# A change to a kernel

A Trainium2 kernel in Tile for eight cores. Each change is traced through the code before it is run; then its result is given, and at the end why.

## The inputs

From the reference program:

~~~python
kernel_name = 'mk_early_fusion_d1_tok_img512_r4_610bca'
~~~

The reference program's inputs, by name, type and shape, before any split over the cores:

~~~text
x: bfloat16 [64, 3, 96, 96]
txt: bfloat16 [64, 77, 128]
L0_tok_W_main: bfloat16 [64, 768]
L0_tok_b_main: bfloat16 [64]
L0_tok_W_sx: bfloat16 [16, 768]
L0_tok_b_sx: bfloat16 [16]
L0_tok_W_sy: bfloat16 [16, 768]
L0_tok_b_sy: bfloat16 [16]
L0_tok_ln_g: bfloat16 [128]
L0_tok_ln_b: bfloat16 [128]
L0_attn_Wq: bfloat16 [128, 512]
L0_attn_Wkv: bfloat16 [128, 1024]
L0_attn_Wo: bfloat16 [512, 128]
L0_attn_bo: bfloat16 [128]
L0_ffn_gate_w: bfloat16 [16, 128]
L0_ffn_expert_bias: bfloat16 [16]
L0_ffn_shared_gate_up: bfloat16 [256, 128]
L0_ffn_shared_down: bfloat16 [128, 128]
L0_ffn_expert_gate_up: bfloat16 [16, 256, 128]
L0_ffn_expert_down: bfloat16 [16, 128, 128]
~~~

## The kernel

This version passes the check below.

~~~python
from concourse import mybir
import concourse.bass as bass
ALU = mybir.AluOpType
ACT = mybir.ActivationFunctionType
BF = mybir.dt.bfloat16
HF = mybir.dt.float16
F32 = mybir.dt.float32
AX = mybir.AxisListType
CORES = ("core_a", "core_b", "hbm")
S = 113
NI = 36
NT = 77
H4 = 4 * S
EPS = 1e-5
def input_shard_spec():
    return {"x": (CORES, None, None, None), "txt": (CORES, None, None)}
def kernel(tc, ins, outs):
    nc = tc.nc
    V, A, P, T = nc.vector, nc.scalar, nc.gpsimd, nc.tensor
    out = outs[0]
    ET = mybir.EngineType
    with tc.sbuf_pool(name="cst", bufs=1) as cst, tc.sbuf_pool(name="wk", bufs=2) as wk, \
            tc.psum_pool(name="ps", bufs=1) as ps, \
            tc.manual_schedule(engines={ET.PE, ET.Activation, ET.DVE, ET.Pool}):
        mm = lambda shape, dt, name: ps.tile(shape, dt, name=name, tag="mm", bufs=2)
        pair = lambda tag, name, rows=128: ps.tile([rows, 2, 512], F32, name=name, tag=tag)
        idf = cst.tile([128, 128], F32, name="idf")
        P.memset(idf[:], 0.0)
        P.affine_select(out=idf[:], in_=idf[:], compare_op=ALU.not_equal, fill=1.0, base=0,
                        pattern=[[-1, 128]], channel_multiplier=1)
        xs = cst.tile([96, 3, 8, 96], BF, name="xs")
        xsrc = ins["x"].rearrange("b c (h p) w -> c h b (p w)", p=8)
        xeng = [nc.sync, nc.scalar, nc.sync]
        txs = cst.tile([NT, 8, 128], BF, name="txs")
        wst = cst.tile([128, 48, 16], BF, name="wst")
        om = cst.tile([128, 128], BF, name="om")
        V.memset(om[:], 1.0 / 128)
        wsr = cst.tile([128, 48, 16], BF, name="wsr")
        mk1 = cst.tile([128, 1], F32, name="mk1")
        mk2 = cst.tile([128, 1], F32, name="mk2")
        for c in range(3):
            dst = xs[:, c].rearrange("q p w -> q (p w)")
            xeng[c].dma_start(out=dst, in_=xsrc[c])
        nc.scalar.dma_start(out=txs[:], in_=ins["txt"].rearrange("b s d -> (b s) d").rearrange("(p j) d -> p j d", j=8))
        A.preload_act_table_set("natural_log_exp_and_others")
        wsx = ins["L0_tok_W_sx"].rearrange("o (c x) -> o c x", x=16)
        wsy = ins["L0_tok_W_sy"].rearrange("o (c x) -> o c x", x=16)
        nc.sync.dma_start(out=wst[0:64], in_=ins["L0_tok_W_main"].rearrange("o (c x) -> o c x", x=16))
        P.dma_start(out=wst[96:128], in_=wsy.unsqueeze(0).to_broadcast([2, 16, 48, 16]))
        P.dma_start(out=wsr[64:96], in_=wsx.unsqueeze(0).to_broadcast([2, 16, 48, 16]))
        P.memset(mk1[:], 1.0)
        P.memset(mk2[:], 1.0)
        P.affine_select(out=mk1[:], in_=mk1[:], compare_op=ALU.is_ge, fill=0.0, base=79, pattern=[[0, 1]], channel_multiplier=-1)
        P.affine_select(out=mk2[:], in_=mk2[:], compare_op=ALU.is_ge, fill=0.0, base=-80, pattern=[[0, 1]], channel_multiplier=1)
        wq = cst.tile([128, 512], BF, name="wq")
        wkv = cst.tile([128, 1024], BF, name="wkv")
        wo = cst.tile([128, 4, 128], BF, name="wo")
        nc.sync.dma_start(out=wkv[:], in_=ins["L0_attn_Wkv"][:, :])
        nc.sync.dma_start(out=wq[:], in_=ins["L0_attn_Wq"][:, :])
        vecb = cst.tile([128, 4], BF, name="vecb")
        col = lambda n: ins[n].rearrange("(o u) -> o u", u=1)
        P.dma_start(out=vecb[0:64, 0:1], in_=col("L0_tok_b_main"))
        P.dma_start(out=vecb[64:96, 0:1], in_=col("L0_tok_b_sx").unsqueeze(0).to_broadcast([2, 16, 1]))
        P.dma_start(out=vecb[96:128, 0:1], in_=col("L0_tok_b_sy").unsqueeze(0).to_broadcast([2, 16, 1]))
        P.dma_start(out=vecb[:, 1:2], in_=col("L0_tok_ln_g"))
        P.dma_start(out=vecb[:, 2:3], in_=col("L0_tok_ln_b"))
        P.dma_start(out=vecb[:, 3:4], in_=col("L0_attn_bo"))
        nc.sync.dma_start(out=wo[:], in_=ins["L0_attn_Wo"].rearrange("(c p) d -> p c d", p=128))
        ebias = cst.tile([S, 16], BF, name="ebias")
        nc.sync.dma_start(out=ebias[:], in_=ins["L0_ffn_expert_bias"].rearrange("(u e) -> u e", u=1).to_broadcast([S, 16]))
        gwT = cst.tile([128, 1, 16], BF, name="gwT")
        guT = cst.tile([128, 1, 17 * 256], BF, name="guT")
        dnT = cst.tile([128, 1, 17 * 128], BF, name="dnT")
        nc.sync.dma_start_transpose(out=gwT[:], in_=ins["L0_ffn_gate_w"][:, :])
        nc.sync.dma_start_transpose(out=guT[:, :, 4096:4352], in_=ins["L0_ffn_shared_gate_up"][:, :])
        nc.sync.dma_start_transpose(out=dnT[:, :, 2048:2176], in_=ins["L0_ffn_shared_down"][:, :])
        nc.sync.dma_start_transpose(out=guT[:, :, 0:4096], in_=ins["L0_ffn_expert_gate_up"].rearrange("e f d -> (e f) d"))
        nc.sync.dma_start_transpose(out=dnT[:, :, 0:2048], in_=ins["L0_ffn_expert_down"].rearrange("e f d -> (e f) d"))
        selfW = cst.tile([128, 3, 2, 128], BF, name="selfW")
        nX = cst.tile([128, 3, 2, 64], BF, name="nX")
        nY = cst.tile([128, 3, 64], BF, name="nY")
        idb = cst.tile([128, 128], BF, name="idb")
        cm = cst.tile([128, 128], BF, name="cm")
        epsc = cst.tile([128, 1], F32, name="epsc")
        V.memset(epsc[:], EPS)
        V.memset(selfW[:, :, :, 96:128], 0.0)
        V.memset(nX[:, :, :, 16:48], 0.0)
        V.memset(nY[:, :, 16:48], 0.0)
        V.tensor_copy(idb[:], idf[:])
        V.tensor_scalar(cm[:], idf[:], -1.0 / 128, None, ALU.add)
        hT = cst.tile([128, 8, S], HF, name="hT")
        hnT = cst.tile([128, 8, S], HF, name="hnT")
        h2T = cst.tile([128, 8, S], HF, name="h2T")
        xnT = cst.tile([128, 8, S], HF, name="xnT")
        qT = cst.tile([128, 4, 8, S], HF, name="qT")
        kT = cst.tile([128, 4, 8, S], HF, name="kT")
        oT = cst.tile([128, 4, 8, S], BF, name="oT")
        XT = cst.tile([128, 3, 2, 288], BF, name="XT")
        vsb = cst.tile([S, 8, 8, 65], HF, name="vsb")
        idh = cst.tile([128, 128], HF, name="idh")
        sel = cst.tile([128, 4, S], BF, name="sel")
        sel4 = cst.tile([128, 4], BF, name="sel4")
        nmz = [cst.tile([S, 2, 64], BF, name="nmz%d" % i) for i in range(2)]
        vec = cst.tile([128, 4], F32, name="vec")
        gcm = cst.tile([128, 128], HF, name="gcm")
        wrm = pair("o", "wrm")
        def warm(n):
            for _ in range(n):
                T.matmul(wrm[:, 0, 0:128], om[:], om[:], start=True, stop=True)
        warm(24)
        xps = []
        for c in range(3):
            xr = wk.tile([96, 6, 8, 16], BF, name="xr", tag="xr", bufs=3)
            V.tensor_copy(xr[:].rearrange("p w y x -> p y w x"), xs[:, c].rearrange("p y (w x) -> p y w x", x=16))
            xp = ps.tile([128, 6, 12, 8], BF, name="xp", tag=("s1", "s2", "mm")[c], bufs=2 if c == 2 else 1)
            for w in range(6):
                T.transpose(xp[:, w].rearrange("p a b -> p (a b)"), xr[:, w].rearrange("p y x -> p (y x)"), idb[0:96, 0:96])
            dst = XT[:, c].rearrange("p s (b h w) -> p s w h b", w=6, h=6)
            src = xp[:].rearrange("p w (h s) b -> p s w h b", s=2)
            xps.append((dst, src))
            warm(2)
        tp = mm([128, 8, 78], BF, "tp")
        for b in range(8):
            T.transpose(tp[:, b, 0:NT], txs[:, b, :], idb[0:NT, 0:NT])
        for c in range(2):
            A.activation(xps[c][0][:, 1], xps[c][1][:, 1], ACT.Copy)
            V.tensor_copy(xps[c][0][:, 0], xps[c][1][:, 0])
        txT = cst.tile([128, 616], HF, name="txT")
        V.tensor_copy(txT[:].rearrange("p (r j) -> p j r", j=8), tp[:, :, 0:NT])
        V.tensor_scalar(wst[64:96, :, 8:16], wsr[64:96, :, 0:8], mk1[64:96], None, ALU.mult)
        V.tensor_scalar(wst[64:96, :, 0:8], wsr[64:96, :, 8:16], mk2[64:96], None, ALU.mult)
        A.activation(xps[2][0][:, 1], xps[2][1][:, 1], ACT.Copy)
        V.tensor_copy(xps[2][0][:, 0], xps[2][1][:, 0])
        wt = mm([128, 3, 2, 128], BF, "wt")
        warm(2)
        for k in range(6):
            T.transpose(wt[:, k // 2, k % 2, :], wst[:, k * 8:(k + 1) * 8, :].rearrange("p a b -> p (a b)"), idb[:])
        A.activation(selfW[:, :, :, 0:96], wt[:, :, :, 0:96], ACT.Copy)
        V.tensor_copy(selfW[:, :, 1, 96:112], wt[:, :, 0, 96:112])
        V.tensor_copy(selfW[:, :, 0, 112:128], wt[:, :, 1, 112:128])
        V.tensor_copy(nX[:, :, :, 0:16], wt[:, :, :, 80:96])
        V.tensor_copy(nX[:, :, :, 48:64], wt[:, :, :, 64:80])
        V.tensor_copy(nY[:, :, 0:16], wt[:, :, 1, 96:112])
        V.tensor_copy(nY[:, :, 48:64], wt[:, :, 0, 112:128])
        P.tensor_copy(vec[:], vecb[:])
        P.tensor_scalar(gcm[:], cm[:], vec[:, 1:2], None, ALU.mult)
        P.memset(vsb[:, :, :, 64:65], 1.0)
        P.tensor_tensor(sel4[:], idf[:, 0:4], idf[:, 64:68], ALU.add)
        P.tensor_copy(sel[:], sel4[:].unsqueeze(2).to_broadcast([128, 4, S]))
        for i in range(2):
            P.memset(nmz[i][:], 0.0)
        P.tensor_copy(idh[:], idf[:])
        sel16 = cst.tile([16, 4, 128], BF, name="sel16")
        P.tensor_copy(sel16[:], idf[0:16, 0:4].unsqueeze(2).to_broadcast([16, 4, 128]))
        P.tensor_copy(hT[:, :, NI:S], txT[:].rearrange("p (b s) -> p b s", b=8))
        cent = pair("s1", "cent")
        for hf in range(2):
            T.matmul(cent[:, hf, 0:308], cm[:], txT[:, hf * 308:hf * 308 + 308], start=True, stop=True)
        sqt = wk.tile([128, 2, 308], BF, name="sqt", bufs=1)
        A.activation(sqt[:], cent[:, :, 0:308], ACT.Square)
        tok = mm([128, 512], F32, "tok")
        k = 0
        for c in range(3):
            for s in range(2):
                T.matmul(tok[:, 0:288], selfW[:, c, s, :], XT[:, c, s, :], start=(k == 0), stop=False, skip_group_check=True)
                k += 1
        vart = pair("s2", "vart")
        for hf in range(2):
            T.matmul(vart[:, hf, 0:308], om[:], sqt[:, hf, :], start=True, stop=True)
        rst = wk.tile([128, 2, 308], F32, name="rst", bufs=1)
        A.activation(rst[:], vart[:, :, 0:308], ACT.Ln, bias=epsc[:])
        A.activation(rst[:], rst[:], ACT.Exp, scale=-0.5)
        tx = tok[:, 0:288].rearrange("p (r w) -> p r w", w=6)
        ty = tok[:, 0:288].rearrange("p (b r) -> p b r", b=8)
        for c in range(3):
            xx = XT[:, c].rearrange("p s (r w) -> p s r w", w=6)
            xy = XT[:, c].rearrange("p s (b r) -> p s b r", b=8)
            T.matmul(tx[64:96, :, 0:5], nX[:, c, 0, 0:32], xx[:, 0, :, 1:6], start=False, stop=False, skip_group_check=True)
            T.matmul(ty[96:128, :, 0:30], nY[:, c, 0:32], xy[:, 0, :, 6:36], start=False, stop=False, skip_group_check=True)
            T.matmul(tx[64:96, :, 1:6], nX[:, c, 0, 32:64], xx[:, 0, :, 0:5], start=False, stop=False, skip_group_check=True)
            T.matmul(ty[96:128, :, 6:36], nY[:, c, 32:64], xy[:, 1, :, 0:30], start=False, stop=False, skip_group_check=True)
            T.matmul(tx[64:96, :, 0:5], nX[:, c, 1, 0:32], xx[:, 1, :, 1:6], start=False, stop=False, skip_group_check=True)
            T.matmul(tx[64:96, :, 1:6], nX[:, c, 1, 32:64], xx[:, 1, :, 0:5], start=False, stop=(c == 2), skip_group_check=True)
        tokb = wk.tile([128, 288], HF, name="tokb", bufs=1)
        A.activation(tokb[:], tok[:, 0:288], ACT.Identity, bias=vec[:, 0:1])
        V.tensor_tensor(hnT[:, :, NI:S].rearrange("p (a b) s -> p a b s", a=2),
                        cent[:, :, 0:308].rearrange("p a (b s) -> p a b s", b=4),
                        rst[:].rearrange("p a (b s) -> p a b s", b=4), ALU.mult)
        tags = ("o", "s1", "s2")
        qk_n = [0]
        def qk_txt(c, isq):
            w, dstT = (wq, qT) if isq else (wkv, kT)
            pp = pair(tags[qk_n[0] % 3], "qk")
            qk_n[0] += 1
            for hf in range(2):
                T.matmul(pp[:, hf, 0:308], w[:, c * 128:(c + 1) * 128], hnT[:, hf * 4:hf * 4 + 4, NI:S], start=True, stop=True)
            return (dstT[:, c, :, NI:S].rearrange("p (a b) s -> p a b s", a=2), pp[:, :, 0:308].rearrange("p a (b s) -> p a b s", b=4), isq)
        def qk_img(c2, isq):
            w, dstT = (wq, qT) if isq else (wkv, kT)
            pp = pair(tags[qk_n[0] % 3], "qk")
            qk_n[0] += 1
            for k in range(2):
                c = c2 * 2 + k
                T.matmul(pp[:, k, 0:288], w[:, c * 128:(c + 1) * 128], hnT[:, :, 0:NI], start=True, stop=True)
            return (dstT[:, c2 * 2:c2 * 2 + 2, :, 0:NI], pp[:, :, 0:288].rearrange("p a (b s) -> p a b s", b=8), isq)
        def ev(o, i, isq, act):
            if act:
                A.activation(o, i, ACT.Copy, scale=0.125 if isq else 1.0)
            elif isq:
                V.tensor_scalar(o, i, 0.125, None, ALU.mult)
            else:
                V.tensor_copy(o, i)
        cen1 = mm([128, 512], F32, "cen1")
        T.matmul(cen1[:, 0:288], cm[:], tokb[:], start=True, stop=True)
        sq1 = wk.tile([128, 288], BF, name="sq1", bufs=1)
        A.activation(sq1[:], cen1[:, 0:288], ACT.Square)
        ev(*qk_txt(0, True), False)
        var1 = mm([128, 512], F32, "var1")
        T.matmul(var1[:, 0:288], om[:], sq1[:], start=True, stop=True)
        rs1 = wk.tile([128, 288], F32, name="rs1", bufs=1)
        A.activation(rs1[:], var1[:, 0:288], ACT.Ln, bias=epsc[:])
        A.activation(rs1[:], rs1[:], ACT.Exp, scale=-0.5)
        ev(*qk_txt(0, False), False)
        t1 = wk.tile([128, 288], HF, name="t1", bufs=1)
        q1 = qk_txt(1, True)
        V.tensor_tensor(t1[:], cen1[:, 0:288], rs1[:], ALU.mult)
        ev(*q1, True)
        P.tensor_scalar(hT[:, :, 0:NI], t1[:].rearrange("p (b r) -> p b r", b=8), vec[:, 1:2], vec[:, 2:3], ALU.mult, ALU.add)
        cbp = mm([128, 4], F32, "cbp")
        T.matmul(cbp[:, 0:1], cm[:], vecb[:, 2:3], start=True, stop=True)
        cbv = cst.tile([128, 1], F32, name="cbv")
        V.tensor_copy(cbv[:], cbp[:, 0:1])
        cen2 = mm([128, 512], F32, "cen2")
        T.matmul(cen2[:, 0:288], gcm[:], t1[:], start=True, stop=True)
        sq2 = wk.tile([128, 288], BF, name="sq2", bufs=1)
        A.activation(sq2[:], cen2[:, 0:288], ACT.Square, bias=cbv[:])
        ev(*qk_txt(1, False), False)
        var2 = mm([128, 512], F32, "var2")
        T.matmul(var2[:, 0:288], om[:], sq2[:], start=True, stop=True)
        rs2 = wk.tile([128, 288], F32, name="rs2", bufs=1)
        A.activation(rs2[:], var2[:, 0:288], ACT.Ln, bias=epsc[:])
        A.activation(rs2[:], rs2[:], ACT.Exp, scale=-0.5)
        ev(*qk_txt(2, True), False)
        q2 = qk_txt(2, False)
        V.scalar_tensor_tensor(hnT[:, :, 0:NI], cen2[:, 0:288].rearrange("p (b r) -> p b r", b=8), cbv[:],
                               rs2[:].rearrange("p (b r) -> p b r", b=8), ALU.add, ALU.mult)
        ev(*q2, True)
        ev(*qk_txt(3, True), True)
        ev(*qk_txt(3, False), False)
        for c2 in range(2):
            ev(*qk_img(c2, True), True)
            ev(*qk_img(c2, False), False)
        gdr = [nc.dram_tensor("gdr%d" % i, [16, H4], BF) for i in range(2)]
        Gb = [cst.tile([128, 16, H4], BF, name="Gb%d" % i) for i in range(2)]
        st = {}
        def do_v(b):
            vp = mm([S, 512], F32, "vp")
            T.matmul(vp[:], hnT[:, b, :], wkv[:, 512:1024], start=True, stop=True)
            A.activation(vsb[:, b, :, 0:64], vp[:].rearrange("p (h d) -> p h d", h=8), ACT.Copy)
        def do_s1(b):
            s1 = pair("s1", "s1", S)
            for c in range(4):
                for p in range(2):
                    r = slice(p * 64, p * 64 + 64)
                    T.matmul(s1[:, p, c * S:(c + 1) * S], qT[r, c, b, :], kT[r, c, b, :], start=True, stop=True)
            V.tensor_reduce(nmz[b % 2][:, :, 0:4], s1[:, :, 0:H4].rearrange("p a (c k) -> p a c k", c=4), AX.X, ALU.max, negate=True)
        def do_s2(b):
            s2 = pair("s2", "s2", S)
            for c in range(4):
                for p in range(2):
                    r = slice(p * 64, p * 64 + 64)
                    T.matmul(s2[:, p, c * S:(c + 1) * S], kT[r, c, b, :], qT[r, c, b, :], start=(c == 0), stop=False, skip_group_check=True)
            for c in range(4):
                for p in range(2):
                    r = slice(p * 64, p * 64 + 64)
                    T.matmul(s2[:, p, c * S:(c + 1) * S], sel[r, c, :], st["nms", b][r, :], start=False, stop=(c == 3), skip_group_check=True)
            pt = wk.tile([S, 2, H4], HF, name="pt", tag="pt", bufs=3)
            A.activation(pt[:], s2[:, :, 0:H4], ACT.Exp)
            st["pt", b] = pt
        def do_pv(b):
            o = pair("o", "o", S)
            pt = st["pt", b]
            for c in range(4):
                for p in range(2):
                    T.matmul(o[:, p, c * 65:(c + 1) * 65], pt[:, p, c * S:(c + 1) * S], vsb[:, b, 2 * c + p, :], start=True, stop=True)
            ov = o[:, :, 0:260].rearrange("p a (c d) -> p a c d", c=4)
            rc = wk.tile([S, 2, 4], F32, name="rc", tag="rc")
            V.reciprocal(rc[:], ov[:, :, :, 64])
            on = wk.tile([S, 4, 2, 64], BF, name="on", tag="on")
            V.tensor_tensor(on[:].rearrange("q c p d -> q p c d"), ov[:, :, :, 0:64],
                            rc[:].unsqueeze(3).to_broadcast([S, 2, 4, 64]), ALU.mult)
            st["on", b] = on
        def do_tr(t):
            tr = mm([128, 5, 114], BF, "tr")
            if 0 <= t - 3 < 8:
                for c in range(4):
                    T.transpose(tr[:, c, 0:S], st["on", t - 3][:, c].rearrange("p a d -> p (a d)"), idb[0:S, 0:S])
            if t < 8:
                T.transpose(tr[:, 4, 0:S], nmz[t % 2][:].rearrange("q a z -> q (a z)"), idb[0:S, 0:S])
                nms = wk.tile([128, S], BF, name="nms", tag="nms")
                V.tensor_copy(nms[:], tr[:, 4, 0:S])
                st["nms", t] = nms
            if 0 <= t - 3 < 8:
                A.activation(oT[:, :, t - 3, :], tr[:, 0:4, 0:S], ACT.Copy)
        alloc = lambda tag, name: ps.tile([128, 512], F32, name=name, tag=tag, bufs=2 if tag == "mm" else 1)
        class Group:
            def __init__(self, b0, nb):
                self.bs, self.n, self.nb = slice(b0, b0 + nb), nb * S, nb
                self.id = b0
            def flat(self, t):
                return t[:, self.bs, :].rearrange("p b s -> p (b s)")
            def wo(self, tag):
                self.ap = alloc(tag, "ap_")
                for c in range(4):
                    T.matmul(self.ap[:, 0:self.n], wo[:, c, :], oT[:, c, self.bs, :].rearrange("p b s -> p (b s)"), start=(c == 0), stop=(c == 3))
            def h2(self):
                V.scalar_tensor_tensor(self.flat(h2T), self.ap[:, 0:self.n], vec[:, 3:4], self.flat(hT), ALU.add, ALU.add)
            def cen(self, tag):
                self.ce = alloc(tag, "cen")
                T.matmul(self.ce[:, 0:self.n], cm[:], self.flat(h2T), start=True, stop=True)
            def sq(self):
                self.s = wk.tile([128, self.n], BF, name="sq", tag="sq%d" % self.id, bufs=1)
                A.activation(self.s[:], self.ce[:, 0:self.n], ACT.Square)
            def var(self, tag):
                self.va = alloc(tag, "var")
                T.matmul(self.va[:, 0:self.n], om[:], self.s[:], start=True, stop=True)
            def rs(self):
                self.r = wk.tile([128, self.n], F32, name="rs", tag="rs%d" % self.id, bufs=1)
                A.activation(self.r[:], self.va[:, 0:self.n], ACT.Ln, bias=epsc[:])
                A.activation(self.r[:], self.r[:], ACT.Exp, scale=-0.5)
            def xn(self):
                V.tensor_tensor(self.flat(xnT), self.ce[:, 0:self.n], self.r[:], ALU.mult)
        class Route:
            def __init__(self, hf):
                self.hf = hf
            def logits(self, tag):
                self.lg = alloc(tag, "lg")
                self.lv = self.lg[0:S, 0:64].rearrange("p (j e) -> p j e", j=4)
                for j in range(4):
                    T.matmul(self.lv[:, j, :], xnT[:, self.hf * 4 + j, :], gwT[:, 0, :], start=True, stop=True)
            def sig(self):
                self.af = wk.tile([S, 4, 16], F32, name="af")
                A.activation(self.af[:], self.lv, ACT.Exp, scale=-1.0)
                A.activation(self.af[:], self.af[:], ACT.Ln, bias=1.0)
                A.activation(self.af[:], self.af[:], ACT.Exp, scale=-1.0)
            def pick(self):
                af = self.af
                rsc = wk.tile([S, 4, 16], F32, name="rsc")
                V.tensor_tensor(rsc[:], af[:], ebias[:].unsqueeze(1).to_broadcast([S, 4, 16]), ALU.add)
                m8 = wk.tile([S, 4, 8], F32, name="m8")
                for j in range(4):
                    V.max(m8[:, j, :], rsc[:, j, :])
                gt = wk.tile([S, 4, 16], F32, name="gt")
                V.tensor_tensor(gt[:], rsc[:], m8[:, :, 2:3].to_broadcast([S, 4, 16]), ALU.is_ge)
                self.gt = gt
            def weigh(self):
                gt = self.gt
                V.tensor_tensor(gt[:], gt[:], self.af[:], ALU.mult)
                gs = wk.tile([S, 4], F32, name="gs")
                V.tensor_reduce(gs[:], gt[:], AX.X, ALU.add)
                V.tensor_scalar(gs[:], gs[:], 1e-9, None, ALU.add)
                gr = wk.tile([S, 4], F32, name="gr")
                V.reciprocal(gr[:], gs[:])
                self.gb = wk.tile([S, 4, 16], BF, name="gb")
                V.tensor_tensor(self.gb[:], gt[:], gr[:].unsqueeze(2).to_broadcast([S, 4, 16]), ALU.mult)
            def spread(self):
                gtp = mm([16, 4, 114], BF, "gtp")
                for j in range(4):
                    T.transpose(gtp[:, j, 0:S], self.gb[:, j, :], idb[0:S, 0:S])
                gts = wk.tile([16, H4], BF, name="gts")
                V.tensor_copy(gts[:].rearrange("p (j s) -> p j s", j=4), gtp[:, :, 0:S])
                self.gts = gts
                nc.sync.dma_start(out=gdr[self.hf][:, :], in_=gts[:])
                for q4 in range(0 if self.hf else 1, 4):
                    nc.sync.dma_start(out=Gb[self.hf][:, q4 * 4:q4 * 4 + 4, :],
                                      in_=gdr[self.hf][q4 * 4:q4 * 4 + 4, :].unsqueeze(0).to_broadcast([128, 4, H4]))
        def do_ot(b):
            tr = mm([128, 4, 114], BF, "tr")
            for c in range(4):
                T.transpose(tr[:, c, 0:S], st["on", b][:, c].rearrange("p a d -> p (a d)"), idb[0:S, 0:S])
            A.activation(oT[:, :, b, :], tr[:, 0:4, 0:S], ACT.Copy)
        gA, g1, g2 = Group(0, 4), Group(4, 3), Group(7, 1)
        rA, rB = Route(0), Route(1)
        do_s1(0)
        do_v(0)
        do_v(1)
        for t in range(8):
            if 0 <= t - 2 < 8:
                do_pv(t - 2)
            if t + 2 < 8:
                do_v(t + 2)
            do_tr(t)
            if t + 1 < 8:
                do_s1(t + 1)
            do_s2(t)
            if t == 6:
                gA.wo("mm")
        gA.h2()
        gA.cen("s1")
        do_pv(6)
        gA.sq()
        do_ot(5)
        gA.var("mm")
        gA.rs()
        do_pv(7)
        do_ot(6)
        gA.xn()
        do_ot(7)
        g1.wo("s2")
        g2.wo("o")
        rA.logits("s1")
        rA.sig()
        g1.h2()
        g1.cen("s2")
        g2.h2()
        g2.cen("o")
        g1.sq()
        rA.pick()
        g1.var("s1")
        g2.sq()
        g1.rs()
        g2.var("mm")
        g2.rs()
        rA.weigh()
        rA.spread()
        g1.xn()
        g2.xn()
        rB.logits("mm")
        rB.sig()
        every = [cst.tile([S, 8, 512], BF, name="every%d" % i) for i in range(2)]
        mine = [cst.tile([S, 512], BF, name="mine%d" % i) for i in range(2)]
        cyc = ("s1", "s2", "o")
        flat = lambda t, hf: t[:, hf * 4:hf * 4 + 4, :].rearrange("p b s -> p (b s)")
        steps = [[(0, 16), (1, 16)]] + [[(hf, e), (hf, e + 1)] for hf in range(2) for e in range(0, 16, 2)]
        accs = []
        xgs, hms = {}, {}
        npair = [0]
        def nextpair(name):
            npair[0] += 1
            return pair(cyc[npair[0] % 3], name)
        def make_xg(n):
            if n >= len(steps):
                return
            hf, e = steps[n][0]
            eng, tag, bufs = (V, "xgv", 3) if n in (1, 2, 5, 9, 12) else (P, "xgp", 8)
            if n in (1, 2):
                gp = nextpair("gp")
                for k in range(2):
                    T.matmul(gp[:, k, 0:H4], sel16[:, e + k, :], rA.gts[:], start=True, stop=True)
                xgs[n] = wk.tile([128, 2, H4], HF, name="xg", tag="xgv", bufs=3)
                V.tensor_tensor(xgs[n][:], flat(xnT, hf).unsqueeze(1).to_broadcast([128, 2, H4]), gp[:, :, 0:H4], ALU.mult)
                return
            xgs[n] = wk.tile([128, 2, H4], HF, name="xg", tag=tag, bufs=bufs)
            eng.tensor_tensor(xgs[n][:], flat(xnT, hf).unsqueeze(1).to_broadcast([128, 2, H4]), Gb[hf][:, e:e + 2, :], ALU.mult)
        def gate_up(n):
            g = nextpair("g")
            for k, (hf, e) in enumerate(steps[n]):
                T.matmul(g[:, k, 0:H4], guT[:, 0, e * 256:e * 256 + 128], flat(xnT, hf), start=True, stop=True)
            sg = wk.tile([128, 2, H4], BF, name="sg", tag="sg", bufs=3)
            A.activation(sg[:], g[:, :, 0:H4], ACT.Silu)
            u = nextpair("u")
            for k, (hf, e) in enumerate(steps[n]):
                T.matmul(u[:, k, 0:H4], guT[:, 0, e * 256 + 128:e * 256 + 256], flat(xnT, hf) if e == 16 else xgs[n][:, k, :], start=True, stop=True)
            hms[n] = wk.tile([128, 2, H4], BF, name="hm", tag="hm", bufs=3)
            V.tensor_tensor(hms[n][:], u[:, :, 0:H4], sg[:], ALU.mult)
        def down(n):
            for k, (hf, e) in enumerate(steps[n]):
                if e == 16:
                    accs.append(alloc("mm", "acc"))
                T.matmul(accs[hf][:, 0:H4], dnT[:, 0, e * 128:(e + 1) * 128], hms[n][:, k, :], start=(e == 16), stop=(e == 15), skip_group_check=True)
        ys = {}
        def finish_y(hf):
            ys[hf] = wk.tile([128, H4], BF, name="y")
            V.tensor_tensor(ys[hf][:], accs[hf][:, 0:H4], flat(h2T, hf), ALU.add)
        def finish(hf, tag):
            y = ys[hf]
            yt = ps.tile([S, 4, 128], BF, name="yt", tag=tag, bufs=2 if tag == "mm" else 1)
            for j in range(4):
                T.transpose(yt[:, j, :], y[:].rearrange("p (t j) -> p j t", j=4)[:, j, :], idb[:])
            A.activation(mine[hf][:], yt[:].rearrange("p j d -> p (j d)"), ACT.Copy)
        last = len(steps) - 1
        for n in range(len(steps)):
            gate_up(n)
            if n == 0:
                rB.pick()
                rB.weigh()
                make_xg(1)
            if n == 1:
                rB.spread()
            make_xg(n + 2)
            if n >= 1:
                down(n - 1)
            if n == 9:
                finish_y(0)
            if n == 11:
                finish(0, "mm")
        down(last)
        finish_y(1)
        finish(1, "s1")
        with tc.collective(replica_groups=[list(range(8))], shared_outs=[every[0][:], every[1][:]], sems=2) as cc:
            incs = []
            for hf in range(2):
                incs.append(cc.remote_dma_broadcast_einops(every[hf][:], mine[hf][:], remote_sem=cc.sems[hf], repeat="R p f -> S p R f"))
            for hf in range(2):
                cc.wait_inc(cc.sems[hf], incs[hf], acquire=[every[hf][:]])
        for hf in range(2):
            nc.sync.dma_start(out=out.rearrange("(r g b) s d -> g r (b s) d", g=2, b=4)[hf].rearrange("r (p j) d -> p r (j d)", j=4),
                              in_=every[hf][:])
~~~

## The check

Each version is built for the chip and then run in the instruction-level simulator with its race detector on. The run must end, and the outputs must be finite and agree with the reference within bounds. A version can fail by a data race, a semaphore race, a deadlock, NaN or inf, wrong values, a read of memory that it has not written, or a refusal by the build. The simulator fills memory that was never written with NaN and refuses most reads of bytes that still belong to an earlier tile. Tile gives a tile its slot at its first write; tiles of one tag take their slots in the order in which the code first writes them, while other ready work may be reordered; a deadlock over slots is found when the kernel is built.

## Change 1, to the kernel above

~~~diff
--- before.py
+++ after.py
@@ -119,20 +119,20 @@
             src = xp[:].rearrange("p w (h s) b -> p s w h b", s=2)
             xps.append((dst, src))
             warm(2)
+        V.tensor_scalar(wst[64:96, :, 8:16], wsr[64:96, :, 0:8], mk1[64:96], None, ALU.mult)
+        V.tensor_scalar(wst[64:96, :, 0:8], wsr[64:96, :, 8:16], mk2[64:96], None, ALU.mult)
         tp = mm([128, 8, 78], BF, "tp")
         for b in range(8):
             T.transpose(tp[:, b, 0:NT], txs[:, b, :], idb[0:NT, 0:NT])
         for c in range(2):
             A.activation(xps[c][0][:, 1], xps[c][1][:, 1], ACT.Copy)
             V.tensor_copy(xps[c][0][:, 0], xps[c][1][:, 0])
+        A.activation(xps[2][0][:, 1], xps[2][1][:, 1], ACT.Copy)
+        V.tensor_copy(xps[2][0][:, 0], xps[2][1][:, 0])
         txT = cst.tile([128, 616], HF, name="txT")
         V.tensor_copy(txT[:].rearrange("p (r j) -> p j r", j=8), tp[:, :, 0:NT])
-        V.tensor_scalar(wst[64:96, :, 8:16], wsr[64:96, :, 0:8], mk1[64:96], None, ALU.mult)
-        V.tensor_scalar(wst[64:96, :, 0:8], wsr[64:96, :, 8:16], mk2[64:96], None, ALU.mult)
-        A.activation(xps[2][0][:, 1], xps[2][1][:, 1], ACT.Copy)
-        V.tensor_copy(xps[2][0][:, 0], xps[2][1][:, 0])
         wt = mm([128, 3, 2, 128], BF, "wt")
-        warm(2)
+        warm(6)
         for k in range(6):
             T.transpose(wt[:, k // 2, k % 2, :], wst[:, k * 8:(k + 1) * 8, :].rearrange("p a b -> p (a b)"), idb[:])
         A.activation(selfW[:, :, :, 0:96], wt[:, :, :, 0:96], ACT.Copy)
@@ -153,6 +153,7 @@
         sel16 = cst.tile([16, 4, 128], BF, name="sel16")
         P.tensor_copy(sel16[:], idf[0:16, 0:4].unsqueeze(2).to_broadcast([16, 4, 128]))
         P.tensor_copy(hT[:, :, NI:S], txT[:].rearrange("p (b s) -> p b s", b=8))
+        warm(10)
         cent = pair("s1", "cent")
         for hf in range(2):
             T.matmul(cent[:, hf, 0:308], cm[:], txT[:, hf * 308:hf * 308 + 308], start=True, stop=True)
@@ -195,14 +196,16 @@
             for hf in range(2):
                 T.matmul(pp[:, hf, 0:308], w[:, c * 128:(c + 1) * 128], hnT[:, hf * 4:hf * 4 + 4, NI:S], start=True, stop=True)
             return (dstT[:, c, :, NI:S].rearrange("p (a b) s -> p a b s", a=2), pp[:, :, 0:308].rearrange("p a (b s) -> p a b s", b=4), isq)
-        def qk_img(c2, isq):
+        def qk_img(g, isq):
             w, dstT = (wq, qT) if isq else (wkv, kT)
             pp = pair(tags[qk_n[0] % 3], "qk")
             qk_n[0] += 1
-            for k in range(2):
-                c = c2 * 2 + k
-                T.matmul(pp[:, k, 0:288], w[:, c * 128:(c + 1) * 128], hnT[:, :, 0:NI], start=True, stop=True)
-            return (dstT[:, c2 * 2:c2 * 2 + 2, :, 0:NI], pp[:, :, 0:288].rearrange("p a (b s) -> p a b s", b=8), isq)
+            for c in range(4):
+                T.matmul(pp[:, c // 2, (c % 2) * 144:(c % 2) * 144 + 144], w[:, c * 128:(c + 1) * 128], hnT[:, g * 4:g * 4 + 4, 0:NI],
+                         start=True, stop=True)
+            o = dstT[:].rearrange("p (a c) b s -> p a c b s", a=2)[:, :, :, g * 4:g * 4 + 4, 0:NI]
+            i = pp[:, :, 0:288].rearrange("p a (c b s) -> p a c b s", c=2, b=4)
+            return o, i, isq
         def ev(o, i, isq, act):
             if act:
                 A.activation(o, i, ACT.Copy, scale=0.125 if isq else 1.0)
@@ -247,9 +250,9 @@
         ev(*q2, True)
         ev(*qk_txt(3, True), True)
         ev(*qk_txt(3, False), False)
-        for c2 in range(2):
-            ev(*qk_img(c2, True), True)
-            ev(*qk_img(c2, False), False)
+        for g in range(2):
+            ev(*qk_img(g, True), True)
+            ev(*qk_img(g, False), False)
         gdr = [nc.dram_tensor("gdr%d" % i, [16, H4], BF) for i in range(2)]
         Gb = [cst.tile([128, 16, H4], BF, name="Gb%d" % i) for i in range(2)]
         st = {}
@@ -277,8 +280,8 @@
             pt = wk.tile([S, 2, H4], HF, name="pt", tag="pt", bufs=3)
             A.activation(pt[:], s2[:, :, 0:H4], ACT.Exp)
             st["pt", b] = pt
-        def do_pv(b):
-            o = pair("o", "o", S)
+        def do_pv(b, tag="o"):
+            o = pair(tag, "o", S)
             pt = st["pt", b]
             for c in range(4):
                 for p in range(2):
@@ -324,9 +327,10 @@
             def var(self, tag):
                 self.va = alloc(tag, "var")
                 T.matmul(self.va[:, 0:self.n], om[:], self.s[:], start=True, stop=True)
-            def rs(self):
+            def ln(self):
                 self.r = wk.tile([128, self.n], F32, name="rs", tag="rs%d" % self.id, bufs=1)
                 A.activation(self.r[:], self.va[:, 0:self.n], ACT.Ln, bias=epsc[:])
+            def ex(self):
                 A.activation(self.r[:], self.r[:], ACT.Exp, scale=-0.5)
             def xn(self):
                 V.tensor_tensor(self.flat(xnT), self.ce[:, 0:self.n], self.r[:], ALU.mult)
@@ -363,8 +367,8 @@
                 V.reciprocal(gr[:], gs[:])
                 self.gb = wk.tile([S, 4, 16], BF, name="gb")
                 V.tensor_tensor(self.gb[:], gt[:], gr[:].unsqueeze(2).to_broadcast([S, 4, 16]), ALU.mult)
-            def spread(self):
-                gtp = mm([16, 4, 114], BF, "gtp")
+            def spread(self, tag):
+                gtp = ps.tile([16, 4, 114], BF, name="gtp", tag=tag, bufs=2 if tag == "mm" else 1)
                 for j in range(4):
                     T.transpose(gtp[:, j, 0:S], self.gb[:, j, :], idb[0:S, 0:S])
                 gts = wk.tile([16, H4], BF, name="gts")
@@ -374,10 +378,11 @@
                 for q4 in range(0 if self.hf else 1, 4):
                     nc.sync.dma_start(out=Gb[self.hf][:, q4 * 4:q4 * 4 + 4, :],
                                       in_=gdr[self.hf][q4 * 4:q4 * 4 + 4, :].unsqueeze(0).to_broadcast([128, 4, H4]))
-        def do_ot(b):
+        def do_ot(b, early=lambda: None):
             tr = mm([128, 4, 114], BF, "tr")
             for c in range(4):
                 T.transpose(tr[:, c, 0:S], st["on", b][:, c].rearrange("p a d -> p (a d)"), idb[0:S, 0:S])
+            early()
             A.activation(oT[:, :, b, :], tr[:, 0:4, 0:S], ACT.Copy)
         gA, g1, g2 = Group(0, 4), Group(4, 3), Group(7, 1)
         rA, rB = Route(0), Route(1)
@@ -396,35 +401,36 @@
             if t == 6:
                 gA.wo("mm")
         gA.h2()
-        gA.cen("s1")
         do_pv(6)
+        gA.cen("mm")
         gA.sq()
         do_ot(5)
-        gA.var("mm")
-        gA.rs()
-        do_pv(7)
-        do_ot(6)
+        do_pv(7, "s1")
+        gA.var("s2")
+        do_ot(6, early=gA.ln)
+        do_ot(7, early=gA.ex)
         gA.xn()
-        do_ot(7)
-        g1.wo("s2")
-        g2.wo("o")
-        rA.logits("s1")
+        g1.wo("s1")
+        rA.logits("o")
+        g2.wo("s2")
         rA.sig()
         g1.h2()
-        g1.cen("s2")
+        g1.cen("s1")
         g2.h2()
-        g2.cen("o")
+        g2.cen("s2")
         g1.sq()
+        g2.sq()
         rA.pick()
-        g1.var("s1")
-        g2.sq()
-        g1.rs()
+        g1.var("o")
+        g1.ln()
+        g1.ex()
         g2.var("mm")
-        g2.rs()
+        g2.ln()
+        g2.ex()
         rA.weigh()
-        rA.spread()
         g1.xn()
         g2.xn()
+        rA.spread("mm")
         rB.logits("mm")
         rB.sig()
         every = [cst.tile([S, 8, 512], BF, name="every%d" % i) for i in range(2)]
@@ -482,12 +488,15 @@
         for n in range(len(steps)):
             gate_up(n)
             if n == 0:
+                make_xg(1)
+            make_xg(n + 2)
+            if n == 0:
                 rB.pick()
+            if n == 1:
                 rB.weigh()
-                make_xg(1)
-            if n == 1:
-                rB.spread()
-            make_xg(n + 2)
+            if n == 2:
+                npair[0] += 1
+                rB.spread(cyc[npair[0] % 3])
             if n >= 1:
                 down(n - 1)
             if n == 9:
~~~

### Trace

**Step 1. Hunks.**
- Setup: the two `wst[64:96]` writes and the `xps[2]` evacuation move earlier; `warm(2)` becomes `warm(6)`. Tag `mm`, tile `wrm` (tag `o`).
- `warm(10)` is added before `cent` (tag `s1`).
- `qk_img` splits by batch half `g`; new PSUM columns and a five-dimensional view.
- `do_pv` takes a tag; `rs` splits into `ln` and `ex`; `spread` takes a tag; `do_ot` gains `early`.
- Tail: tags of `cen`, `var`, `wo`, `logits`, `do_pv(7)` change, and `rA.spread` follows the `xn` calls.
- Expert loop: `make_xg` precedes `rB.pick`; `weigh` moves to n=1; `spread` to n=2 on a rotating pair, with `npair[0] += 1`.

**Step 2. Setup.** Could `wst` be computed before its inputs exist? `wsr[64:96]` comes from `P.dma_start(out=wsr[64:96]...)`, and `mk1`, `mk2` from Pool selects, all earlier in the code. Nothing Pool does before them waits for VectorE. Inputs and output start at partition 64, one quadrant. Rows 0–63 and 96–127 of `wst` still arrive by DMA.
The `mm` order is `xp`(c=2), `tp`, `wt`. `wt` needs the slot of `xp`(2), whose two readers now come before `txT`, still before `wt`. `tok` then needs the slot of `tp`, whose reader is the `txT` copy, also earlier. These close.

**Step 3. Warm matmuls.** Is `wrm` still the owner of tag `o` at `warm(10)`? The next `o` tile is the first `qk_txt(0, True)`, with `tags[0]`, well after `cent`. `om` and `wrm` are unchanged. No engine reads `wrm`.

**Step 4. `qk_img`.** The widths: `hnT[:, g*4:g*4+4, 0:NI]` is 4×36 = 144 columns. c=0 writes `pp[:,0,0:144]`, c=1 `pp[:,0,144:288]`, c=2 `pp[:,1,0:144]`, c=3 `pp[:,1,144:288]`. All lie within 512 fp32.
Does the second `start=True` in a bank ruin the first? The Trainium skill's PSUM page says it clears written-bits over the bank, not data. Each group is one matmul, so nothing accumulates afterwards and c=0's data stays.
Mapping: `(a c)` with a=2 gives chunk 2a+c, and PSUM holds chunk c at bank c//2, half c%2. These match. Over g=0,1 every batch is covered for all four chunks of `qT` and `kT`.

Operand dimensions: both views are [128,2,2,4,36]. Is a fifth dimension illegal? The skill's SBUF page describes the operand encoding as a 4-D layout with a separate channel count. In addition the destination strides are 1808, 904, 113, 1; since 2×904 = 1808, a and c fold to one dim of four. The source strides 512, 144, 36, 1 fold to [512,2],[1,288]. Either way each side has at most three real free dims. Whether the builder folds is not printed, a small residual risk. `activation`, `tensor_scalar` and `tensor_copy` may all read PSUM, and the outputs are fp16 in SBUF.
The twelve `qk` tiles keep the same tag rotation, and each is evacuated at once.

**Step 5. Tail slots, up to `gA.xn`.** Four engines run in code order here, so a tile needing a slot whose last reader comes later would deadlock if that reader is behind the tile's first write on its engine's queue, or waits for work that is.
`mm`: `ap_`A (t=6), `tr`(7), `cen`A, `tr`(5), `tr`(6), `tr`(7'). `cen`A takes the slot freed by `gA.h2()`, earlier. `tr`(5) takes the slot freed by the reads of `tr`(7) in the loop. `cen`A stays live until `gA.xn`, so the `do_ot` tiles turn over in the other slot, each freed by its own `oT` copy. Two slots suffice.
`do_pv(6)` uses `o` after `o`(5). `do_pv(7, "s1")` follows `s1`(7), already read by its `tensor_reduce`. `gA.var("s2")` follows the exponential of `s2`(7).
`on` has two buffers: `on`(7) needs `on`(5), read by `do_ot(5)`, which precedes `do_pv(7, "s1")`.
Engine cycles: PE runs pv6, cenA, ot5, pv7, varA, ot6, ot7. ScalarE runs sqA, oT5, Ln, oT6, Exp, oT7. VectorE runs h2A, on6, on7, xnA. `varA` waits on sqA, before oT5; ot7 waits on on7, which waits on pv7. No cycle.
`early=gA.ln` creates `self.r` before `early=gA.ex` reads it.

**Step 6. Tail slots, after `gA.xn`.** `g1.wo("s1")` follows `o`(7), read by VectorE before. `rA.logits("o")` follows `o`(6). `g2.wo("s2")` follows `var`A, read by `ln`. `g1.cen("s1")` follows `g1.ap`, freed by `g1.h2`; `g2.cen("s2")` likewise by `g2.h2`. `g1.var("o")` follows `lg`, freed by the first activation of `rA.sig()`. `g2.var("mm")` finds `cen`A and `tr` both freed. `rA.spread("mm")` takes the second slot; `rB.logits("mm")` takes that of `g2.va`, already read by `g2.ln()`.
Does `rB.logits` have its input? It reads `xnT` batches 4–7, from `g1.xn` and `g2.xn`, both earlier. VectorE runs pick, weigh, xn1, xn2, gts; PE runs var1, var2, `gtp`, logits B. No cycle.

**Step 7. Expert loop.** `cyc` = s1, s2, o.
n=0: g is count 1 `s2` (after `g2.ce`, read by `xn`); u is 2 `o`; gp(1) is 3 `s1` (after `g1.ce`); gp(2) is 4 `s2`, after g(0), read by Silu. `rA.gts` exists.
n=1: g 5 `o`, after u(0), read by `hms[0]`; u 6 `s1`, after gp(1), read by `xgs[1]`. `down(0)` takes both `mm` slots for the accumulators; `gtp`A and `lg`B have been read.
Would `rB.spread` now starve on `mm`? It does not use it: n=2 takes g 7 `s2`, u 8 `o`, then the count becomes 9 and `cyc[0]` is `s1`, after u(1), read by `hms[1]`. `bufs` becomes 1, as for that tag.
n=3 continues with 10 `s2`, 11 `o`; n=4 takes 12 `s1` after `gtp`B, read by the `gts` copy. At n=11 `finish(0, "mm")` has `accs[0]`'s slot, freed at n=9. The last `finish(1, "s1")` follows read pairs.

**Step 8. Late `Gb[1]`.** Is it read before it is written? The first reader is `make_xg(9)`, at n=7, on VectorE; `spread` is at n=2. `Gb[0]` entries 0–3 are never loaded, but steps 1 and 2 use `gp`; step 3 starts at e=4. `rB.gb` is written at n=1 by `weigh`, after `pick` at n=0, so `spread` finds it. `gts` has two buffers for two routes.

**Step 9. Forecast.** No slot cycle, unwritten read or value change was found. The riskiest new access is the split view in `qk_img`; `i = pp[:, :, 0:288].rearrange("p a (c b s) -> p a c b s", c=2, b=4)` matches the written columns exactly, leaving only the dimension count in slight doubt. The forecast is a pass.

Verdict before the run: it passes the check (chance of passing: 88 in 100).

### Result

The version passed the check.

## Why change 1 passed

A near version deadlocked:

~~~text
concourse.bass_interp.DeadlockException: Deadlock detected!
Tile gtp_1020 (needed by I-1021, InstMatmult from kernel.py::373) is waiting for a slot of tag 'mm' of pool 'ps' (bufs=2); all of that tag's slots are held by acc_1004, acc_1006.
If the tiles on a line above must be live at the same time, raise bufs= for their tag or give some of them another tag.
Core 0, ins I-1022, InstMatmult from kernel.py::373 deadlocked waiting for instruction I-1021, InstMatmult from kernel.py::373 to start in instruction I-1022
Core 0, ins I-1023, InstMatmult from kernel.py::373 deadlocked waiting for instruction I-1021, InstMatmult from kernel.py::373 to start in instruction I-1023
[cut]
~~~

From that version to this one:

~~~diff
--- before.py
+++ after.py
@@ -368,6 +368,6 @@
                 self.gb = wk.tile([S, 4, 16], BF, name="gb")
                 V.tensor_tensor(self.gb[:], gt[:], gr[:].unsqueeze(2).to_broadcast([S, 4, 16]), ALU.mult)
-            def spread(self):
-                gtp = mm([16, 4, 114], BF, "gtp")
+            def spread(self, tag):
+                gtp = ps.tile([16, 4, 114], BF, name="gtp", tag=tag, bufs=2 if tag == "mm" else 1)
                 for j in range(4):
                     T.transpose(gtp[:, j, 0:S], self.gb[:, j, :], idb[0:S, 0:S])
@@ -431,5 +431,5 @@
         g1.xn()
         g2.xn()
-        rA.spread()
+        rA.spread("mm")
         rB.logits("mm")
         rB.sig()
@@ -496,5 +496,6 @@
                 rB.weigh()
             if n == 2:
-                rB.spread()
+                npair[0] += 1
+                rB.spread(cyc[npair[0] % 3])
             if n >= 1:
                 down(n - 1)
~~~

The place most likely to break was the late `rB.spread`. At n=1 `down(0)` runs `accs.append(alloc("mm", "acc"))` for both halves, and tag `mm` has two slots. The accumulators then stay live: `accs[0]` until `finish_y(0)` at n=9, `accs[1]` until `finish_y(1)` after the loop. The near version took `gtp` from `mm` at n=2. Its message names exactly that: `gtp_1020` waits for `mm` (bufs=2), held by `acc_1004` and `acc_1006`. The release at n=9 is VectorE's read of `accs[0]`, which needs `down` matmuls that lie behind the transposes on the PE queue; that queue runs in code order, so the wait never ends.

Here `npair[0] += 1` and `rB.spread(cyc[npair[0] % 3])` at n=2 move the count from 8 to 9 and pick `s1`, whose previous holder, u of n=1, is read by `hms[1]`. The increment also keeps the rotation: n=3 starts at 10, `s2`. The new `tag` argument sets `bufs` to 1 for it. The earlier passing kernel was protected by order: it called `rB.spread()` at n=1 before `down(n - 1)` took the slots.

The rule, that a tile waits while all slots of its tag are held by live tiles, comes from the message; the lifetimes come from the code.

The trace in hindsight. Step 7 decided it: it asked whether `rB.spread` would starve on `mm`, saw both slots go to the accumulators, and counted to `cyc[0]`, `s1`. Recounted, the pair numbers 1 to 12 and their tags hold. One small false statement, in step 4: of the twelve `qk` tiles "each is evacuated at once". The tiles `q1` and `q2` each have a VectorE instruction between matmuls and `ev`; the true fact is that each is evacuated before the next `qk` tile, so the conclusion stands. The pass settles the doubt left in steps 4 and 9: the builder and simulator accept the split view in `qk_img`. On a chip it is not run.

To carry over. When a change moves a PSUM tile's first write later in the code, recount which tiles of its tag are already live there and which later line releases them; a borrowed tag must have a slot whose last reader is not behind the new tile's first write on a queue that runs in code order, and does not wait for work that is.
